# A change to a kernel

A Trainium2 kernel in Tile. Each change is traced through the code before it is run; then its result is given, and at the end why.

## The inputs

From the reference program:

~~~python
kernel_name = 'mk_prb_d1_jaxref_r8_73d949'
_drawn_inputs = setup_inputs
def setup_inputs(seed: int=0):
    np.random.seed(seed)
    _w = jnp.asarray
    def _L0_attn_setup():
        import jax, jax.numpy as jnp
        import numpy as np
        from math import sqrt
        ROPE_BASE = 6000.0
        def _rope_tables(seq_len, rope_dim, dtype):
            inv_freq = 1.0 / ROPE_BASE ** (jnp.arange(0, rope_dim, 2, dtype=jnp.float32) / rope_dim)
            t = jnp.arange(seq_len, dtype=jnp.float32)
            freqs = jnp.outer(t, inv_freq)
            emb = jnp.concatenate([freqs, freqs], axis=-1)
            return (jnp.cos(emb).astype(dtype), jnp.sin(emb).astype(dtype))
        def _rotate_half(x):
            x1, x2 = jnp.split(x, 2, axis=-1)
            return jnp.concatenate([-x2, x1], axis=-1)
        key = jax.random.key(seed)
        k1, k2, k3 = jax.random.split(key, 3)
        B, S, D = (2, 256, 128)
        H, DK = (16, 64)
        x = jax.random.normal(k1, (B, S, D), dtype=jnp.float32)
        W_qkv = jax.random.normal(k2, (3, H, DK, D), dtype=jnp.float32) * 0.02
        W_o = jax.random.normal(k3, (D, H * DK), dtype=jnp.float32) * 0.02
        return {'x': x, 'W_qkv': W_qkv, 'W_o': W_o}
    _L0_attn_in = _L0_attn_setup()
    def _L0_ffn_setup():
        import jax, jax.numpy as jnp
        import numpy as np
        TOP_K = 2
        key = jax.random.key(seed)
        ks = jax.random.split(key, 5)
        B, T, D, F, E = (2, 256, 128, 512, 8)
        x = jax.random.normal(ks[0], (B, T, D), dtype=jnp.float32)
        router_w = jax.random.normal(ks[1], (D, E + 1), dtype=jnp.float32) * 0.02
        router_b = jax.random.normal(ks[2], (E + 1,), dtype=jnp.float32) * 0.02
        w1 = jax.random.normal(ks[3], (E, D, F), dtype=jnp.float32) * 0.02
        w2 = jax.random.normal(ks[4], (E, F, D), dtype=jnp.float32) * 0.02
        return {'x': x, 'router_w': router_w, 'router_b': router_b, 'w1': w1, 'w2': w2}
    _L0_ffn_in = _L0_ffn_setup()
    _d = {'L0_attn_x': _L0_attn_in['x'], 'L0_attn_W_qkv': _L0_attn_in['W_qkv'], 'L0_attn_W_o': _L0_attn_in['W_o'], 'L0_ffn_router_w': _L0_ffn_in['router_w'], 'L0_ffn_router_b': _L0_ffn_in['router_b'], 'L0_ffn_w1': _L0_ffn_in['w1'], 'L0_ffn_w2': _L0_ffn_in['w2']}
    _x0 = _d['L0_attn_x']
    _d['L0_attn_x'] = jax.random.normal(jax.random.fold_in(jax.random.key(seed), 1), (32, 256, 128), dtype=_x0.dtype)
    del _x0
    return _d
def setup_inputs(seed=0):
    import zlib
    import numpy as np
    out = dict(_drawn_inputs(seed))
    spreads = {}
    factors = {'L0_ffn_router_b': 4.64,
     'L0_ffn_w1': 5.693,
     'L0_ffn_w2': 5.602,
     'L0_attn_W_qkv': 2.808,
     'L0_attn_W_o': 2.831}
    for name, (base, spread) in spreads.items():
        noise = np.random.default_rng([zlib.crc32(name.encode()), seed]).standard_normal(out[name].shape)
        drawn = base * np.exp(spread * noise) if base else spread * noise
        out[name] = jnp.asarray(drawn.astype(out[name].dtype))
    for name, factor in factors.items():
        out[name] = (out[name] * factor).astype(out[name].dtype)
    return out
~~~

## The kernel

This version passes the check below. Lines that stand in the diff are not repeated here, as marked.

~~~python
import math
from contextlib import ExitStack
import numpy as np
import concourse.bass as bass
import concourse.tile as tile
from concourse import mybir
from concourse.masks import make_identity
from concourse._compat import with_exitstack
F32 = mybir.dt.float32
F32R = mybir.dt.float32r
BF16 = mybir.dt.bfloat16
I32 = mybir.dt.int32
U32 = mybir.dt.uint32
AF = mybir.ActivationFunctionType
ALU = mybir.AluOpType
AX = mybir.AxisListType
PSUM = bass.MemoryType.PSUM
DRAM = bass.MemoryType.DRAM
P = 128
SEQ = 256
D = 128
H = 16
DK = 64
FF = 512
E = 8
E1 = 9
GT = 512
BLK = 512
BIG = 1.0e30
ROPE_BASE = 6000.0
def n_blocks(ntok):
    return 2 * ntok // BLK + E
@with_exitstack
def tile_attention_moe(
    ctx: ExitStack,
    tc: tile.TileContext,
    x: bass.AP,
    wqk: bass.AP,
    wv: bass.AP,
    wo: bass.AP,
    rw: bass.AP,
    rb: bass.AP,
    w1: bass.AP,
    w2: bass.AP,
    rope: bass.AP,
    mask: bass.AP,
    tri: bass.AP,
    iota: bass.AP,
    out: bass.AP,
):
    nc = tc.nc
    NB_, S_, D_ = x.shape
    NTOK = NB_ * S_
    NT = NTOK // P
    NG = NTOK // GT
    NBLK = n_blocks(NTOK)
    NSLOT = NBLK * BLK
    NJ = NTOK // BLK
    xf = x.rearrange("b s d -> (b s) d")
    of = out.rearrange("b s d -> (b s) d")
    def grp(ap, g):
        return ap[g * GT : (g + 1) * GT, :].rearrange("(n p) d -> p n d", p=P)
    dram = ctx.enter_context(tc.tile_pool(name="dram", bufs=1, space=DRAM))
    dr3 = ctx.enter_context(tc.tile_pool(name="dr3", bufs=3, space=DRAM))
    cp = ctx.enter_context(tc.tile_pool(name="cp", bufs=1))
    p1 = ctx.enter_context(tc.tile_pool(name="p1", bufs=1))
    p2 = ctx.enter_context(tc.tile_pool(name="p2", bufs=2))
    p3 = ctx.enter_context(tc.tile_pool(name="p3", bufs=3))
    p4 = ctx.enter_context(tc.tile_pool(name="p4", bufs=4))
    p6 = ctx.enter_context(tc.tile_pool(name="p6", bufs=6))
    psA = ctx.enter_context(tc.tile_pool(name="psA", bufs=2, space=PSUM))
    psS = ctx.enter_context(tc.tile_pool(name="psS", bufs=2, space=PSUM))
    psT = ctx.enter_context(tc.tile_pool(name="psT", bufs=2, space=PSUM))
    psO = ctx.enter_context(tc.tile_pool(name="psO", bufs=1, space=PSUM))
    psY = ctx.enter_context(tc.tile_pool(name="psY", bufs=1, space=PSUM))
    xnd = dram.tile([NTOK, D], F32, name="xnd")
    xnt = dram.tile([NG, P, 2, GT], F32, name="xnt")
    accd = dram.tile([NTOK, D], F32, name="accd")
# ... lines 79 to 92 stand in the diff
        nc.scalar.copy(hi, src)
        nc.vector.tensor_tensor(out=lo, in0=src, in1=hi.bitcast(F32), op=ALU.subtract)
    def mm3(ps, ah, al, bh, bl, first=True, last=True):
        nc.tensor.matmul(ps, ah, bh, start=first, stop=False)
        nc.tensor.matmul(ps, ah, bl, start=False, stop=False)
        nc.tensor.matmul(ps, al, bh, start=False, stop=last)
    NQK = 2 * 2 * 4 * P
    wqk_h = cp.tile([P, NQK], F32R, name="wqk_h")
    wqk_l = cp.tile([P, NQK], F32R, name="wqk_l")
    wv_h = cp.tile([P, H * DK], F32R, name="wv_h")
    wv_l = cp.tile([P, H * DK], F32R, name="wv_l")
    wo_h = cp.tile([P, 8, P], F32R, name="wo_h")
# ... lines 105 to 119 stand in the diff
        nc.vector.memset(rwt, 0.0)
# ... lines 121 to 127 stand in the diff
    iota_sb = cp.tile([P, NIO], F32, name="iota_sb")
    def route_constants():
        trit = p2.tile([P, P], F32, tag="trit", name="trit", bufs=1)
        nc.sync.dma_start(trit, tri)
        nc.vector.tensor_copy(tri_sb, trit)
        nc.vector.memset(ones_sb, 1.0)
        nc.sync.dma_start(iota_sb, iota)
    io_e = iota_sb[:, 0:E1]
    io_blk = iota_sb[:, 16 : 16 + NBLK]
# ... lines 137 to 159 stand in the diff
    def after(n, f):
        later.setdefault(now[0] + n, []).append(f)
    def run_later():
        for f in later.pop(now[0], []):
            f()
    def flush_later():
# ... lines 166 to 179 stand in the diff
        return xn
    def turn_x(g, xn):
        ps = psA.tile([P, GT], F32, tag="psA", name="ps_xt")
        for i in range(4):
            nc.tensor.transpose(ps[:, i * P : (i + 1) * P], xn[:, i, :], ident)
        hl = p2.tile([P, 2, GT], F32R, tag="xhl", name="xhl")
        split(hl[:, 0, :], hl[:, 1, :], ps)
        nc.sync.dma_start(xnt[g], hl.bitcast(F32))
        return hl
    def logits(g, hl):
        pl = psA.tile([P, 4, 128], F32, tag="psA", name="ps_lg")
        for i in range(4):
            mm3(pl[:, i, 0:16], hl[:, 0, i * P : (i + 1) * P], hl[:, 1, i * P : (i + 1) * P], rw_h, rw_l)
        nc.vector.tensor_tensor(
# ... lines 194 to 211 stand in the diff
            xs = []
            for k in range(2):
                wh, wl = wcols(q, k)
                ps = psA.tile([P, 2, SEQ], F32, tag="psA", name="ps_x")
                mm3(ps, wh, wl, hl[:, 0, :], hl[:, 1, :])
                a = p2.tile([P, 2, SEQ], F32, tag=f"ma{k}", name="ma", bufs=1)
                b = p2.tile([P, 2, SEQ], F32, tag=f"mb{k}", name="mb", bufs=1)
                nc.vector.tensor_tensor(out=a, in0=ps, in1=cosb, op=ALU.mult)
                nc.vector.tensor_tensor(out=b, in0=ps, in1=sinb, op=ALU.mult)
                xs.append((a, b))
            (x1c, x1s), (x2c, x2s) = xs
            v = lambda t: t[:, q, :].rearrange("p (a b) -> p a b", a=2)
            nc.gpsimd.tensor_tensor(out=v(st["r1"]), in0=x1c, in1=x2s, op=ALU.subtract)
            nc.gpsimd.tensor_tensor(out=v(st["r2"]), in0=x2c, in1=x1s, op=ALU.add)
        def keep(q):
            hl = st["hl"]
            for k in range(2):
                wh, wl = wcols(q, 2 + k)
                ps = psA.tile([P, GT], F32, tag="psA", name="ps_n")
                mm3(ps, wh, wl, hl[:, 0, :], hl[:, 1, :])
                nc.scalar.copy(st["n"][:, k, q, :], ps)
        def bounce():
            dq = st["dq"]
            f = lambda t: t.rearrange("p a b -> p (a b)")
            dv = dq.rearrange("h r a b -> h r (a b)")
            nc.sync.dma_start(dv[:, 0:16, :], f(st["r1"]))
            nc.sync.dma_start(dv[:, 16:32, :], f(st["r2"]))
            for k in range(2):
                nc.sync.dma_start(dv[4 * k : 4 * k + 4, 32:64, :], f(st["n"][:, k]))
            qk = [p6.tile([P, 2, GT], F32, tag="qk", name="qk") for _ in range(4)]
            src = dq.rearrange("(j w) r a b -> (w r) j a b", w=2)
            for j in range(4):
                nc.sync.dma_start(qk[j], src[:, j])
            st["qk"] = qk
            st["v"] = p2.tile([P, 4, 8 * DK], F32, tag="v", name="v")
        def val(i):
            hl = st["hl"]
            ps = psA.tile([P, 8 * DK], F32, tag="psA", name="ps_v")
            c = slice(hq * 8 * DK, (hq + 1) * 8 * DK)
            t = slice(i * P, (i + 1) * P)
            mm3(ps, hl[:, 0, t], hl[:, 1, t], wv_h[:, c], wv_l[:, c])
            nc.scalar.copy(st["v"][:, i, :], ps)
        steps = [
            lambda: (load(), rot(0)), lambda: rot(1), lambda: keep(0), lambda: (keep(1), bounce()),
            lambda: val(0), lambda: val(1), lambda: val(2), lambda: val(3),
        ]
        return st, steps
    ysum = {}
    class Step:
        pass
    def scores(p):
        qk, t0 = p.st["qk"][p.j], p.b * SEQ
        s = [psS.tile([P, 384], F32, tag="psS", name="ps_s") for _ in range(2)]
        for c in range(2):
            for w in range(2):
                r = slice(w * DK, (w + 1) * DK)
                o = s[w][:, 0:P] if c == 0 else s[w][:, P:384]
                nc.tensor.matmul(
                    o, qk[r, 0, t0 + c * P : t0 + (c + 1) * P], qk[r, 1, t0 : t0 + (c + 1) * P],
                    start=True, stop=True,
                )
        nm = p4.tile([P, 4], F32, tag="nm", name="nm")
        p.sm = p4.tile([P, 4], F32, tag="sm", name="sm")
        p.pr = []
        for w in range(2):
            e = p6.tile([P, 384], F32, tag="pr", name="pr")
            p.pr.append(e)
            for c in range(2):
                q = slice(0, P) if c == 0 else slice(P, 384)
                k = slice(2 * w + c, 2 * w + c + 1)
                nc.vector.tensor_tensor_reduce(
                    out=s[w][:, q], in0=s[w][:, q], in1=mask_sb[:, q], scale=-0.125, scalar=3.0e38,
                    op0=ALU.add, op1=ALU.min, accum_out=nm[:, k],
                )
                nc.scalar.activation(e[:, q], s[w][:, q], AF.Exp, bias=nm[:, k], scale=-1.0, accum_out=p.sm[:, k])
    def flip(p):
        rs = p4.tile([P, 4], F32, tag="rs", name="rs")
        nc.vector.reciprocal(rs, p.sm)
        p.et = []
        for w in range(2):
            e = p.pr[w]
            for c in range(2):
                q = slice(0, P) if c == 0 else slice(P, 384)
                nc.vector.tensor_scalar(
                    out=e[:, q], in0=e[:, q], scalar1=rs[:, 2 * w + c : 2 * w + c + 1], scalar2=None, op0=ALU.mult
                )
            pt = psT.tile([P, 384], F32, tag="psT", name="ps_t")
            for c in range(3):
                nc.tensor.transpose(pt[:, c * P : (c + 1) * P], e[:, c * P : (c + 1) * P], ident)
            et = p4.tile([P, 384], F32, tag="et", name="et")
            nc.scalar.copy(et, pt)
            p.et.append(et)
    def mix_in(p):
        st, j, b, t0 = p.st, p.j, p.b, p.b * SEQ
        if b == 0:
            st["o"] = psO.tile([P, GT], F32, tag="psO", name="ps_o")
        po, v = st["o"], st["v"]
        for w in range(2):
            et = p.et[w]
            oo = po[w * DK : (w + 1) * DK, t0 : t0 + SEQ]
            hc = (2 * j + w) * DK
            nc.tensor.matmul(oo, v[:, 2 * b, hc : hc + DK], et[:, 0:SEQ], start=True, stop=False)
            nc.tensor.matmul(oo[:, P:], v[:, 2 * b + 1, hc : hc + DK], et[:, SEQ:], start=False, stop=True)
        if b == 1:
            oh = p2.tile([P, GT], F32R, tag="oh", name="oh")
            ol = p2.tile([P, GT], F32R, tag="ol", name="ol")
            split(oh, ol, po)
            after(1, lambda: project(p.g, p.hq * 4 + j, oh, ol))
    def project(g, c, oh, ol):
        if c == 0:
            ysum[g] = psY.tile([P, GT], F32, tag="psY", name="ps_y")
        mm3(ysum[g], wo_h[:, c, :], wo_l[:, c, :], oh, ol, first=c == 0, last=c == 7)
        if c == 7:
            ys = p2.tile([P, GT], F32, tag="ys", name="ys")
            nc.scalar.copy(ys, ysum.pop(g))
            after(1, lambda: finish(g, ys))
    def finish(g, ys):
        ps = psA.tile([P, 4, P], F32, tag="psA", name="ps_at")
        for i in range(4):
            nc.tensor.transpose(ps[:, i, :], ys[:, i * P : (i + 1) * P], ident)
        xt = p3.tile([P, 4, D], F32, tag="xt", name="xt")
        nc.sync.dma_start(xt, grp(xf, g))
        nc.vector.tensor_tensor(out=xt, in0=xt, in1=ps, op=ALU.add)
        nc.sync.dma_start(grp(accd, g), xt)
    gate = cp.tile([P, NT, 2], F32, name="gate")
    gid = cp.tile([P, NT], F32, name="gid")
# ... lines 338 to 351 stand in the diff
            nc.sync.dma_start(t[:, 0, :], w1[e])
            nc.sync.dma_start(t[:, 1, :], w2[e])
            hl = p2.tile([P, 2, 2, FF], F32R, tag="wt", name="ehl")
# ... lines 355 to 449 stand in the diff
            if i == 0:
                box["xn"] = p2.tile([P, 4, D], F32, tag="xn", name="xn")
                nc.sync.dma_start(box["xn"], grp(xnd, g))
            t = g * 4 + i
            for c in range(2):
                ins = nc.gpsimd.indirect_dma_start(
                    out=xg[:, :], out_offset=bass.IndirectOffsetOnAxis(ap=slot[:, c, t : t + 1], axis=0),
                    in_=box["xn"][:, i, :], in_offset=None,
                )
                tc.declare_no_dep(ins.ins, group="scatter", reason="every row of xg is written once")
                tc.add_to_no_dep_group("scatter", ins.ins)
                tc.keep_in_program_order(ins)
        return [lambda i=i: one(i) for i in range(4)]
    def moe():
        wts, xbs, hls, hhs, pys = {}, {}, {}, {}, {}
        def fetch(j):
            wt = p2.tile([P, 2, 2, FF], F32R, tag=("wt", "wt", "v")[j % 3], name="wt")
            wts[j] = wt
            nc.gpsimd.indirect_dma_start(
                out=wt.bitcast(F32).rearrange("p a b c -> p (a b c)"), out_offset=None, in_=wsc[:, :],
                in_offset=bass.IndirectOffsetOnAxis(ap=bidx[:, j : j + 1], axis=0),
            )
        def fetch_x(j):
            xb = p2.tile([P, 4, D], F32, tag="xb", name="xb")
            nc.sync.dma_start(xb, xg[j * BLK : (j + 1) * BLK, :].rearrange("(n p) d -> p n d", p=P))
            xbs[j] = xb
        def turn(j):
            xb = xbs.pop(j)
            ps = psT.tile([P, BLK], F32, tag="psT", name="ps_xb")
            for i in range(4):
                nc.tensor.transpose(ps[:, i * P : (i + 1) * P], xb[:, i, :], ident)
            hl = p2.tile([P, 2, BLK], F32R, tag="xhl", name="xbl")
            split(hl[:, 0], hl[:, 1], ps)
            hls[j] = hl
        def front(j, f):
            wt, hl = wts[j], hls[j]
            fc = slice(f * P, (f + 1) * P)
            pool, tag = ((psA, "psA"), (psS, "psS"))[f % 2]
            ph = pool.tile([P, BLK], F32, tag=tag, name="ps_h")
            mm3(ph, wt[:, 0, 0, fc], wt[:, 1, 0, fc], hl[:, 0, :], hl[:, 1, :])
            hg = p2.tile([P, BLK], F32, tag="hg", name="hg")
            nc.scalar.activation(hg, ph, AF.Gelu)
            hh = p6.tile([P, 2, BLK], F32R, tag="qk", name="hh")
            nc.vector.tensor_copy(hh[:, 0], hg)
            nc.vector.tensor_tensor(out=hh[:, 1], in0=hg, in1=hh[:, 0].bitcast(F32), op=ALU.subtract)
            hhs[j, f] = hh
        def back(j, f):
            wt, hh = wts[j], hhs.pop((j, f))
            fc = slice(f * P, (f + 1) * P)
            if f == 0:
                pool, tag = ((psY, "psY"), (psO, "psO"))[j % 2]
                pys[j] = pool.tile([P, BLK], F32, tag=tag, name="ps_my")
            mm3(pys[j], wt[:, 0, 1, fc], wt[:, 1, 1, fc], hh[:, 0], hh[:, 1], first=f == 0, last=f == 3)
            if f == 3:
                ys = p2.tile([P, BLK], F32, tag="ys", name="mys")
                nc.scalar.copy(ys, pys.pop(j))
                pys[j] = ys
        def store(j):
            ys = pys.pop(j)
            pt = psT.tile([P, 4, P], F32, tag="psT", name="ps_yt")
            for i in range(4):
                nc.tensor.transpose(pt[:, i, :], ys[:, i * P : (i + 1) * P], ident)
            yt = p2.tile([P, 4, D], F32, tag="oh", name="yt")
            nc.scalar.copy(yt, pt)
            nc.sync.dma_start(yg[j * BLK : (j + 1) * BLK, :].rearrange("(n p) d -> p n d", p=P), yt)
        LAG = 3
        for j in range(min(3, NBLK)):
            fetch(j)
        fetch_x(0)
        fetch_x(1)
        turn(0)
        for i in range(4 * NBLK + LAG + 3):
            j, f = divmod(i, 4)
            if j < NBLK:
                if f == 1 and j + 2 < NBLK:
                    fetch_x(j + 2)
                if f == 1 and j + 1 < NBLK:
                    turn(j + 1)
                front(j, f)
            k = i - LAG
            if 0 <= k < 4 * NBLK:
                back(*divmod(k, 4))
                if k % 4 == 3 and k // 4 + 3 < NBLK:
                    fetch(k // 4 + 3)
            k -= 2
            if k >= 0 and k % 4 == 3:
                store(k // 4)
    def combine_steps(g):
        box = {}
        def one(i):
            if i == 0:
                box["xn"] = p2.tile([P, 4, D], F32, tag="xn", name="xn")
                nc.sync.dma_start(box["xn"], grp(xnd, g))
                box["ac"] = p3.tile([P, 4, D], F32, tag="xt", name="xt")
                nc.sync.dma_start(box["ac"], grp(accd, g))
                box["y"] = [p2.tile([P, 4, D], F32, tag=("xb", "hg")[c], name="yy") for c in range(2)]
            yy = box["y"]
            t = g * 4 + i
            for c in range(2):
                ins = nc.gpsimd.indirect_dma_start(
                    out=yy[c][:, i, :], out_offset=None, in_=yg[:, :],
                    in_offset=bass.IndirectOffsetOnAxis(ap=gslot[:, c, t : t + 1], axis=0),
                )
        def add(i):
            xn, ac, yy = box["xn"], box["ac"], box["y"]
            t = g * 4 + i
            for src, gt in ((xn, gid[:, t : t + 1]), (yy[0], gate[:, t, 0:1]), (yy[1], gate[:, t, 1:2])):
                nc.vector.scalar_tensor_tensor(
                    out=ac[:, i, :], in0=src[:, i, :], scalar=gt, in1=ac[:, i, :], op0=ALU.mult, op1=ALU.add
                )
            if i == 3:
# ... lines 561 to 578 stand in the diff
            for b in range(2):
                p = Step()
# ... lines 581 to 587 stand in the diff
            hl = turn_x(g, xn)
            after(2, lambda: logits(g, hl))
        after(2, second)
    def tick(i):
        if i < NF:
            p = flow[i]
            p.st = sts[p.u]
            scores(p)
        if todo:
            todo.pop(0)()
        if 0 <= i - 2 < NF:
            mix_in(flow[i - 2])
        run_later()
# ... lines 601 to 611 stand in the diff
        late += fetches
        lgrp += [g] * 4
        addq += adds
    nlate, nadd = 0, 0
    LAGC = 6
    for i in range(NF + 2):
        u, k = divmod(i, 8)
        if i == MID:
            flush_later()
            while early:
                f = early.pop(0)
# ... lines 623 to 630 stand in the diff
                f = early.pop(0)
                if f:
                    f()
        else:
            if nlate < len(late) and i >= 16 * (lgrp[nlate] + 1) + 8:
                late[nlate]()
                nlate += 1
            if nlate - nadd > LAGC:
                addq[nadd]()
                nadd += 1
        now[0] = i
        tick(i)
    flush_later()
    while nadd < len(addq):
        if nlate < len(late):
            late[nlate]()
            nlate += 1
        addq[nadd]()
        nadd += 1
_INS = ["x", "wqk", "wv", "wo", "rw", "rb", "w1", "w2", "rope", "mask", "tri", "iota"]
def constants(ntok):
    inv = (1.0 / np.float32(ROPE_BASE) ** (np.arange(0, 32, 2, dtype=np.float32) / np.float32(32))).astype(np.float32)
    ang = np.outer(np.arange(SEQ, dtype=np.float32), inv).astype(np.float32)
    rope = np.stack([np.cos(ang), np.sin(ang)]).astype(np.float32)
    rope = np.ascontiguousarray(np.tile(rope.transpose(2, 0, 1), (8, 1, 1)))
    dm = np.triu(np.full((P, P), -BIG, np.float32), 1)
    mask = np.concatenate([dm, np.zeros((P, P), np.float32), dm], axis=1)
    tri = np.triu(np.ones((P, P), np.float32), 1)
    nblk, nj = n_blocks(ntok), ntok // BLK
    row = np.zeros(16 + nblk + nj + 65, np.float32)
    row[:E1] = np.arange(E1)
    row[16 : 16 + nblk] = np.arange(nblk)
    row[16 + nblk : 16 + nblk + nj] = np.arange(nj) * BLK
    row[16 + nblk + nj : -1] = np.tril(np.ones((E, E), np.float32), -1).ravel()
    iota = np.tile(row, (P, 1)).astype(np.float32)
    iota[:, -1] = np.arange(P)
    return {"rope": rope, "mask": mask, "tri": tri, "iota": iota}
def layout(L0_attn_x, L0_attn_W_qkv, L0_attn_W_o, L0_ffn_router_w, L0_ffn_router_b, L0_ffn_w1, L0_ffn_w2):
    w = np.asarray(L0_attn_W_qkv)
# ... lines 670 to 676 stand in the diff
    d = {
        "x": L0_attn_x, "wqk": wqk, "wv": wv, "wo": wo, "rw": L0_ffn_router_w, "rb": L0_ffn_router_b,
        "w1": L0_ffn_w1, "w2": w2,
    }
    d = {k: np.ascontiguousarray(v) for k, v in d.items()}
    d.update(constants(L0_attn_x.shape[0] * L0_attn_x.shape[1]))
    return d
def kernel(**inputs):
    import concourse.bacc as bacc
    from concourse.bass_utils import run_bass_kernel_spmd
    data = layout(**inputs)
    nc = bacc.Bacc("TRN2", target_bir_lowering=False, num_devices=1)
    arrays, args = {}, []
    for name in _INS:
        a = data[name]
        arrays[f"in_{name}"] = a
        args.append(nc.dram_tensor(f"in_{name}", a.shape, mybir.dt.from_np(a.dtype), kind="ExternalInput").ap())
    shape = data["x"].shape
    args.append(nc.dram_tensor("out_0", shape, F32, kind="ExternalOutput").ap())
    with tile.TileContext(nc) as tc:
        tile_attention_moe(tc, *args)
    r = run_bass_kernel_spmd(nc, [arrays], core_ids=[0])
    return r.results[0]["out_0"]
~~~

## The check

Each version is built for the chip and then run in the instruction-level simulator with its race detector on. The run must end, and the outputs must be finite and agree with the reference within bounds. A version can fail by a data race, a semaphore race, a deadlock, NaN or inf, wrong values, a read of memory that it has not written, or a refusal by the build. The simulator fills memory that was never written with NaN and refuses most reads of bytes that still belong to an earlier tile. Tile gives a tile its slot at its first write; tiles of one tag take their slots in the order in which the code first writes them, while other ready work may be reordered; a deadlock over slots is found when the kernel is built.

## Change 1, to the kernel above

~~~diff
--- before.py
+++ after.py
@@ -79,14 +79,14 @@
     xg = dram.tile([NSLOT + NTOK, D], F32, name="xg")
     yg = dram.tile([NSLOT + P, D], F32, name="yg")
     wsc = dram.tile([E * P, 4 * FF], F32, name="wsc")
+    eps = cp.tile([P, 1], F32, name="eps")
+    nc.vector.memset(eps, 1e-5)
+    warm = cp.tile([P, 1], F32, name="warm")
+    nc.scalar.activation(warm, eps, AF.Sqrt)
     ident = cp.tile([P, P], F32, name="ident")
     make_identity(nc, ident)
     rope_sb = cp.tile([P, 2, SEQ], F32, name="rope_sb")
-    nc.sync.dma_start(rope_sb, rope)
     mask_sb = cp.tile([P, 384], F32, name="mask_sb")
-    nc.sync.dma_start(mask_sb, mask)
-    eps = cp.tile([P, 1], F32, name="eps")
-    nc.vector.memset(eps, 1e-5)
     cosb = rope_sb[:, 0:1, :].to_broadcast([P, 2, SEQ])
     sinb = rope_sb[:, 1:2, :].to_broadcast([P, 2, SEQ])
     def split(hi, lo, src):
@@ -105,15 +105,16 @@
     wo_l = cp.tile([P, 8, P], F32R, name="wo_l")
     rw_h = cp.tile([P, 16], F32R, name="rw_h")
     rw_l = cp.tile([P, 16], F32R, name="rw_l")
-    def load_split(hi, lo, src, n):
+    def load_split(hi, lo, src):
+        n = src.shape[1]
+        t = p2.tile([P, 1024], F32, tag="wt", name="wtmp")
+        nc.sync.dma_start(t[:, :n], src)
         for c in range(0, n, 512):
-            m = min(512, n - c)
-            t = p2.tile([P, 512], F32, tag="hg", name="wtmp")
-            nc.sync.dma_start(t[:, :m], src[:, c : c + m])
-            split(hi[:, c : c + m], lo[:, c : c + m], t[:, :m])
-    def weights_first():
-        load_split(wqk_h, wqk_l, wqk, NQK)
-        load_split(wv_h, wv_l, wv, H * DK)
+            d = slice(c, min(n, c + 512))
+            split(hi[:, d], lo[:, d], t[:, d])
+    def wqk_half(hq):
+        c = slice(hq * 1024, (hq + 1) * 1024)
+        load_split(wqk_h[:, c], wqk_l[:, c], wqk[:, c])
     rwt = cp.tile([P, 16], F32, name="rwt")
     rbb = cp.tile([P, E1], F32, name="rbb")
     def weights_rest():
@@ -121,7 +122,7 @@
         nc.sync.dma_start(rwt[:, :E1], rw)
         split(rw_h, rw_l, rwt)
         nc.sync.dma_start(rbb, rb.partition_broadcast(P))
-        load_split(wo_h.rearrange("p a b -> p (a b)"), wo_l.rearrange("p a b -> p (a b)"), wo, H * DK)
+        load_split(wo_h.rearrange("p a b -> p (a b)"), wo_l.rearrange("p a b -> p (a b)"), wo)
     tri_sb = cp.tile([P, P], BF16, name="tri_sb")
     ones_sb = cp.tile([P, P], BF16, name="ones_sb")
     NIO = iota.shape[1]
@@ -137,23 +138,20 @@
     io_thr = iota_sb[:, 16 + NBLK : 16 + NBLK + NJ]
     io_p = iota_sb[:, NIO - 1 : NIO]
     io_tri = iota_sb[:, NIO - 65 : NIO - 1]
-    mean = cp.tile([P, NT], F32, name="mean")
     rstd = cp.tile([P, NT], F32, name="rstd")
-    def stats(g0, g1):
-        n = (g1 - g0) * 4
-        mv = p1.tile([P, NT, 2], F32, tag="mv", name="mv")
-        for g in range(g0, g1):
-            xt = p3.tile([P, 4, D], F32, tag="xt", name="xt")
-            nc.sync.dma_start(xt, grp(xf, g))
-            for i in range(4):
-                bs = p4.tile([P, 6], F32, tag="bs", name="bs")
-                nc.vector.bn_stats(out=bs, in_=xt[:, i, :])
-                nc.vector.bn_aggr(out=mv[:, g * 4 + i, :], in_=bs)
+    mv = cp.tile([P, NT, 2], F32, name="mv")
+    def moments(g):
+        xt = p3.tile([P, 4, D], F32, tag="xt", name="xt")
+        nc.sync.dma_start(xt, grp(xf, g))
+        for i in range(4):
+            bs = p4.tile([P, 6], F32, tag="bs", name="bs")
+            nc.vector.bn_stats(out=bs, in_=xt[:, i, :])
+            nc.vector.bn_aggr(out=mv[:, g * 4 + i, :], in_=bs)
+        return xt
+    def spread(g0, g1):
         sl = slice(g0 * 4, g1 * 4)
-        nc.vector.tensor_copy(mean[:, sl], mv[:, sl, 0])
-        sd = p1.tile([P, NT], F32, tag="sd", name="sd")
-        nc.scalar.activation(sd[:, sl], mv[:, sl, 1], AF.Sqrt, bias=eps)
-        nc.vector.reciprocal(rstd[:, sl], sd[:, sl])
+        nc.scalar.activation(rstd[:, sl], mv[:, sl, 1], AF.Sqrt, bias=eps)
+        nc.vector.reciprocal(rstd[:, sl], rstd[:, sl])
     lg = cp.tile([P, NT, E1], F32, name="lg")
     later = {}
     now = [0]
@@ -166,14 +164,15 @@
         while later:
             now[0] += 1
             run_later()
-    def norm(g):
-        xt = p3.tile([P, 4, D], F32, tag="xt", name="xt")
-        nc.sync.dma_start(xt, grp(xf, g))
+    def norm(g, xt=None):
+        if xt is None:
+            xt = p3.tile([P, 4, D], F32, tag="xt", name="xt")
+            nc.sync.dma_start(xt, grp(xf, g))
         xn = p2.tile([P, 4, D], F32, tag="xn", name="xn")
         for i in range(4):
             t = g * 4 + i
             nc.vector.tensor_scalar(
-                out=xn[:, i, :], in0=xt[:, i, :], scalar1=mean[:, t : t + 1], scalar2=rstd[:, t : t + 1],
+                out=xn[:, i, :], in0=xt[:, i, :], scalar1=mv[:, t, 0:1], scalar2=rstd[:, t : t + 1],
                 op0=ALU.subtract, op1=ALU.mult,
             )
         nc.sync.dma_start(grp(xnd, g), xn)
@@ -194,18 +193,20 @@
             out=lg[:, g * 4 : g * 4 + 4, :], in0=pl[:, :, 0:E1],
             in1=rbb.unsqueeze(1).to_broadcast([P, 4, E1]), op=ALU.add,
         )
-    def proj_steps(g, hq):
+    def proj_steps(g, hq, ready=None):
         st = {}
         def load():
-            hl = p2.tile([P, 2, GT], F32R, tag="xhl2", name="xhl2")
-            nc.sync.dma_start(hl.bitcast(F32), xnt[g])
+            hl = ready
+            if hl is None:
+                hl = p2.tile([P, 2, GT], F32R, tag="xhl2", name="xhl2")
+                nc.sync.dma_start(hl.bitcast(F32), xnt[g])
             st["hl"] = hl
             st["dq"] = dr3.tile([8, DK, 2, GT], F32, tag="dq", name="dq")
             st["r1"] = p2.tile([P, 2, GT], F32, tag="r1", name="r1")
             st["r2"] = p2.tile([P, 2, GT], F32, tag="r2", name="r2")
             st["n"] = p1.tile([P, 2, 2, GT], F32, tag="nn", name="nn")
         def wcols(q, k):
-            c = ((q * 2 + hq) * 4 + k) * P
+            c = ((hq * 2 + q) * 4 + k) * P
             return wqk_h[:, c : c + P], wqk_l[:, c : c + P]
         def rot(q):
             hl = st["hl"]
@@ -338,14 +339,19 @@
     slot = cp.tile([P, 2, NT], I32, name="slot")
     gslot = cp.tile([P, 2, NT], I32, name="gslot")
     bidx = cp.tile([P, NBLK], I32, name="bidx")
-    def zero_fill():
-        z = p1.tile([P, D], F32, tag="zz", name="zz")
-        nc.vector.memset(z, 0.0)
-        n = NSLOT // P
-        for i in range(0, n, 8):
-            ins = nc.gpsimd.dma_start(xg[i * P : (i + 8) * P, :].rearrange("(n p) d -> p n d", p=P), z.unsqueeze(1).to_broadcast([P, 8, D]))
+    zero = cp.tile([P, D], F32, name="zero")
+    def zero_step(i):
+        def f():
+            if i == 0:
+                nc.vector.memset(zero, 0.0)
+                ins = nc.sync.dma_start(yg[NSLOT:, :], zero)
+                tc.keep_in_program_order(ins)
+            ins = nc.sync.dma_start(
+                xg[i * 8 * P : (i + 1) * 8 * P, :].rearrange("(n p) d -> p n d", p=P),
+                zero.unsqueeze(1).to_broadcast([P, 8, D]),
+            )
             tc.keep_in_program_order(ins)
-        nc.gpsimd.dma_start(yg[NSLOT:, :], z)
+        return f
     def expert_step(e):
         def f():
             t = p2.tile([P, 2, FF], F32, tag="wt", name="ewt")
@@ -355,95 +361,127 @@
             split(hl[:, 0], hl[:, 1], t)
             nc.sync.dma_start(wsc[e * P : (e + 1) * P, :], hl.bitcast(F32).rearrange("p a b c -> p (a b c)"))
         return f
-    def route():
+    rt = {}
+    def route_softmax(g0, g1):
+        n = (g1 - g0) * 4
+        sl = slice(g0 * 4, g1 * 4)
+        B3 = [P, n, E1]
+        lv = lg[:, sl, :]
+        r = p2.tile([P, NT], F32, tag="r_a", name="r_a")
+        nc.vector.tensor_reduce(out=r[:, :n], in_=lv, axis=AX.X, op=ALU.max)
+        nc.vector.tensor_tensor(out=lv, in0=lv, in1=r[:, :n].unsqueeze(2).to_broadcast(B3), op=ALU.subtract)
+        nc.scalar.activation(lv, lv, AF.Exp)
+        def second():
+            q = p2.tile([P, NT], F32, tag="r_a", name="r_b")
+            nc.vector.tensor_reduce(out=q[:, :n], in_=lv, axis=AX.X, op=ALU.add)
+            nc.vector.reciprocal(q[:, :n], q[:, :n])
+            nc.vector.tensor_tensor(out=lv, in0=lv, in1=q[:, :n].unsqueeze(2).to_broadcast(B3), op=ALU.mult)
+        after(1, second)
+    tix = cp.tile([P, 2, NT], F32, name="tix")
+    def route_top(g):
+        tv = p2.tile([P, 4, 8], F32, tag="r_tv", name="r_tv")
+        ti = p2.tile([P, 4, 8], U32, tag="r_ti", name="r_ti")
+        for i in range(4):
+            pv = lg[:, g * 4 + i, :]
+            nc.vector.max(out=tv[:, i, :], in_=pv)
+            nc.vector.max_index(out=ti[:, i, :], in_max=tv[:, i, :], in_values=pv)
+        sl = slice(g * 4, g * 4 + 4)
+        nc.vector.tensor_copy(gate[:, sl, :], tv[:, :, 0:2])
+        nc.vector.tensor_copy(tix[:, :, sl], ti[:, :, 0:2].rearrange("p a b -> p b a"))
+    def route_steps():
         B3 = [P, NT, E1]
         n3 = NT * E1
-        big = [p2.tile([P, 4 * FF], F32, tag="wt", name="r_big") for _ in range(2)]
-        view = lambda k, i: big[k][:, i * n3 : (i + 1) * n3].rearrange("p (a b) -> p a b", b=E1)
-        mx = p1.tile([P, NT], F32, tag="r_a", name="r_a")
-        nc.vector.tensor_reduce(out=mx, in_=lg, axis=AX.X, op=ALU.max)
-        pb = view(0, 0)
-        nc.vector.tensor_tensor(out=pb, in0=lg, in1=mx.unsqueeze(2).to_broadcast(B3), op=ALU.subtract)
-        nc.scalar.activation(pb, pb, AF.Exp)
-        sm = p1.tile([P, NT], F32, tag="r_a", name="r_s")
-        nc.vector.tensor_reduce(out=sm, in_=pb, axis=AX.X, op=ALU.add)
-        nc.vector.reciprocal(sm, sm)
-        nc.vector.tensor_tensor(out=pb, in0=pb, in1=sm.unsqueeze(2).to_broadcast(B3), op=ALU.mult)
-        tv = p2.tile([P, NT, 8], F32, tag="xb", name="r_tv")
-        ti = p2.tile([P, NT, 8], U32, tag="hg", name="r_ti")
-        for t in range(NT):
-            nc.vector.max(out=tv[:, t, :], in_=pb[:, t, :])
-            nc.vector.max_index(out=ti[:, t, :], in_max=tv[:, t, :], in_values=pb[:, t, :])
-        nc.vector.tensor_copy(gate, tv[:, :, 0:2])
-        ix = p1.tile([P, 2, NT], F32, tag="r_ix", name="r_ix")
-        for c in range(2):
-            nc.vector.tensor_copy(ix[:, c, :], ti[:, :, c])
-        oh = [view(0, 1), view(0, 2)]
-        for c in range(2):
+        ns = {}
+        def view(k, i):
+            return ns["big"][k][:, i * n3 : (i + 1) * n3].rearrange("p (a b) -> p a b", b=E1)
+        def s0():
+            ns["big"] = [p2.tile([P, 4 * FF], F32, tag="wt", name="r_big") for _ in range(2)]
+            ns["oh"] = oh = [view(0, 1), view(0, 2)]
+            for c in range(2):
+                nc.vector.tensor_tensor(
+                    out=oh[c], in0=tix[:, c, :].unsqueeze(2).to_broadcast(B3),
+                    in1=io_e.unsqueeze(1).to_broadcast(B3), op=ALU.is_equal,
+                )
+        def s1():
+            oh = ns["oh"]
+            t0 = p2.tile([P, NT], F32, tag="r_a", name="r_t0")
+            nc.vector.tensor_tensor(out=gid, in0=oh[0][:, :, E], in1=gate[:, :, 0], op=ALU.mult)
+            nc.vector.tensor_tensor(out=t0, in0=oh[1][:, :, E], in1=gate[:, :, 1], op=ALU.mult)
+            nc.vector.tensor_tensor(out=gid, in0=gid, in1=t0, op=ALU.add)
+            ns["m"] = p1.tile(B3, BF16, tag="r_m", name="r_m")
+            nc.vector.tensor_tensor(out=ns["m"], in0=oh[0], in1=oh[1], op=ALU.add)
+        HT = min(32, NT)
+        def count(dst, lhs):
+            def f():
+                for a in range(0, NT, HT):
+                    ps = psA.tile([P, HT, E1], F32, tag="psA", name="ps_r")
+                    nc.tensor.matmul(ps, lhs, ns["m"][:, a : a + HT, :], start=True, stop=True)
+                    nc.vector.tensor_copy(view(*dst)[:, a : a + HT, :], ps)
+            return f
+        def scan(k, i):
+            def f():
+                cur = ns.get("cur", view(0, 0))
+                nxt = view(1, 1 + i)
+                nc.vector.tensor_copy(nxt[:, 0:k, :], cur[:, 0:k, :])
+                nc.vector.tensor_tensor(out=nxt[:, k:, :], in0=cur[:, k:, :], in1=cur[:, : NT - k, :], op=ALU.add)
+                ns["cur"] = nxt
+            return f
+        def s2():
+            pre, cur, tot = view(1, 0), ns["cur"], view(0, 0)
+            nc.vector.tensor_tensor(out=pre, in0=pre, in1=cur, op=ALU.add)
+            nc.vector.tensor_tensor(out=pre, in0=pre, in1=tot, op=ALU.subtract)
+        def s3():
+            cnt = ns["cur"][:, NT - 1, 0:E]
+            cmp_ = p1.tile([P, E, NJ], F32, tag="r_cmp", name="r_cmp")
             nc.vector.tensor_tensor(
-                out=oh[c], in0=ix[:, c, :].unsqueeze(2).to_broadcast(B3),
-                in1=io_e.unsqueeze(1).to_broadcast(B3), op=ALU.is_equal,
+                out=cmp_, in0=cnt.unsqueeze(2).to_broadcast([P, E, NJ]),
+                in1=io_thr.unsqueeze(1).to_broadcast([P, E, NJ]), op=ALU.is_gt,
             )
-        t0 = p1.tile([P, NT], F32, tag="r_a", name="r_t0")
-        nc.vector.tensor_tensor(out=gid, in0=oh[0][:, :, E], in1=gate[:, :, 0], op=ALU.mult)
-        nc.vector.tensor_tensor(out=t0, in0=oh[1][:, :, E], in1=gate[:, :, 1], op=ALU.mult)
-        nc.vector.tensor_tensor(out=gid, in0=gid, in1=t0, op=ALU.add)
-        m = p1.tile(B3, BF16, tag="r_m", name="r_m")
-        nc.vector.tensor_tensor(out=m, in0=oh[0], in1=oh[1], op=ALU.add)
-        pre = view(1, 0)
-        tot = pb
-        HT = min(32, NT)
-        for dst, lhs in ((pre, tri_sb), (tot, ones_sb)):
-            for a in range(0, NT, HT):
-                ps = psA.tile([P, HT, E1], F32, tag="psA", name="ps_r")
-                nc.tensor.matmul(ps, lhs, m[:, a : a + HT, :], start=True, stop=True)
-                nc.vector.tensor_copy(dst[:, a : a + HT, :], ps)
-        cum = [view(1, 1), view(1, 2)]
-        cur, k, i = tot, 1, 0
+            nb = p1.tile([P, E], F32, tag="r_nb", name="r_nb")
+            nc.vector.tensor_reduce(out=nb, in_=cmp_, axis=AX.X, op=ALU.add)
+            c2 = p1.tile([P, E, E], F32, tag="r_c2", name="r_c2")
+            nc.vector.tensor_tensor(
+                out=c2, in0=nb.unsqueeze(1).to_broadcast([P, E, E]),
+                in1=io_tri.rearrange("p (a b) -> p a b", a=E), op=ALU.mult,
+            )
+            beg = p1.tile([P, E], F32, tag="r_beg", name="r_beg")
+            end = p1.tile([P, E], F32, tag="r_end", name="r_end")
+            nc.vector.tensor_reduce(out=beg, in_=c2, axis=AX.X, op=ALU.add)
+            nc.vector.tensor_tensor(out=end, in0=beg, in1=nb, op=ALU.add)
+            base = p1.tile([P, E1], F32, tag="r_base", name="r_base")
+            nc.vector.memset(base, float(NSLOT))
+            nc.vector.tensor_scalar(out=base[:, 0:E], in0=beg, scalar1=float(BLK), scalar2=None, op0=ALU.mult)
+            ns["base"], ns["end"] = base, end
+        def s4():
+            pre = view(1, 0)
+            nc.vector.tensor_tensor(out=pre, in0=pre, in1=ns["base"].unsqueeze(1).to_broadcast(B3), op=ALU.add)
+        def s5(c):
+            def f():
+                oh = ns["oh"][c]
+                t0 = p2.tile([P, NT], F32, tag="r_a", name="r_t0")
+                nc.vector.tensor_tensor(out=oh, in0=oh, in1=view(1, 0), op=ALU.mult)
+                nc.vector.tensor_reduce(out=t0, in_=oh, axis=AX.X, op=ALU.add)
+                nc.vector.tensor_copy(slot[:, c, :], t0)
+                nc.vector.tensor_scalar(out=t0, in0=t0, scalar1=float(NSLOT), scalar2=None, op0=ALU.min)
+                nc.vector.tensor_copy(gslot[:, c, :], t0)
+            return f
+        def s6():
+            be = ns["big"][0][:, 3 * n3 : 3 * n3 + NBLK * E].rearrange("p (a b) -> p a b", b=E)
+            nc.vector.tensor_tensor(
+                out=be, in0=io_blk.unsqueeze(2).to_broadcast([P, NBLK, E]),
+                in1=ns["end"].unsqueeze(1).to_broadcast([P, NBLK, E]), op=ALU.is_ge,
+            )
+            ej = p1.tile([P, NBLK], F32, tag="r_ej", name="r_ej")
+            nc.vector.tensor_reduce(out=ej, in_=be, axis=AX.X, op=ALU.add)
+            nc.vector.tensor_scalar(out=ej, in0=ej, scalar1=float(E - 1), scalar2=float(P), op0=ALU.min, op1=ALU.mult)
+            nc.vector.tensor_scalar(out=ej, in0=ej, scalar1=io_p, scalar2=None, op0=ALU.add)
+            nc.vector.tensor_copy(bidx, ej)
+        out_ = [s0, s1, count((1, 0), tri_sb), count((0, 0), ones_sb)]
+        k, i = 1, 0
         while k < NT:
-            nxt = cum[i]
-            nc.vector.tensor_copy(nxt[:, 0:k, :], cur[:, 0:k, :])
-            nc.vector.tensor_tensor(out=nxt[:, k:, :], in0=cur[:, k:, :], in1=cur[:, : NT - k, :], op=ALU.add)
-            cur, k, i = nxt, 2 * k, 1 - i
-        nc.vector.tensor_tensor(out=pre, in0=pre, in1=cur, op=ALU.add)
-        nc.vector.tensor_tensor(out=pre, in0=pre, in1=tot, op=ALU.subtract)
-        cnt = cur[:, NT - 1, 0:E]
-        cmp_ = p1.tile([P, E, NJ], F32, tag="r_cmp", name="r_cmp")
-        nc.vector.tensor_tensor(
-            out=cmp_, in0=cnt.unsqueeze(2).to_broadcast([P, E, NJ]),
-            in1=io_thr.unsqueeze(1).to_broadcast([P, E, NJ]), op=ALU.is_gt,
-        )
-        nb = p1.tile([P, E], F32, tag="r_nb", name="r_nb")
-        nc.vector.tensor_reduce(out=nb, in_=cmp_, axis=AX.X, op=ALU.add)
-        c2 = p1.tile([P, E, E], F32, tag="r_c2", name="r_c2")
-        nc.vector.tensor_tensor(
-            out=c2, in0=nb.unsqueeze(1).to_broadcast([P, E, E]),
-            in1=io_tri.rearrange("p (a b) -> p a b", a=E), op=ALU.mult,
-        )
-        beg = p1.tile([P, E], F32, tag="r_beg", name="r_beg")
-        end = p1.tile([P, E], F32, tag="r_end", name="r_end")
-        nc.vector.tensor_reduce(out=beg, in_=c2, axis=AX.X, op=ALU.add)
-        nc.vector.tensor_tensor(out=end, in0=beg, in1=nb, op=ALU.add)
-        base = p1.tile([P, E1], F32, tag="r_base", name="r_base")
-        nc.vector.memset(base, float(NSLOT))
-        nc.vector.tensor_scalar(out=base[:, 0:E], in0=beg, scalar1=float(BLK), scalar2=None, op0=ALU.mult)
-        nc.vector.tensor_tensor(out=pre, in0=pre, in1=base.unsqueeze(1).to_broadcast(B3), op=ALU.add)
-        for c in range(2):
-            nc.vector.tensor_tensor(out=oh[c], in0=oh[c], in1=pre, op=ALU.mult)
-            nc.vector.tensor_reduce(out=t0, in_=oh[c], axis=AX.X, op=ALU.add)
-            nc.vector.tensor_copy(slot[:, c, :], t0)
-            nc.vector.tensor_scalar(out=t0, in0=t0, scalar1=float(NSLOT), scalar2=None, op0=ALU.min)
-            nc.vector.tensor_copy(gslot[:, c, :], t0)
-        be = big[0][:, 3 * n3 : 3 * n3 + NBLK * E].rearrange("p (a b) -> p a b", b=E)
-        nc.vector.tensor_tensor(
-            out=be, in0=io_blk.unsqueeze(2).to_broadcast([P, NBLK, E]),
-            in1=end.unsqueeze(1).to_broadcast([P, NBLK, E]), op=ALU.is_ge,
-        )
-        ej = p1.tile([P, NBLK], F32, tag="r_ej", name="r_ej")
-        nc.vector.tensor_reduce(out=ej, in_=be, axis=AX.X, op=ALU.add)
-        nc.vector.tensor_scalar(out=ej, in0=ej, scalar1=float(E - 1), scalar2=float(P), op0=ALU.min, op1=ALU.mult)
-        nc.vector.tensor_scalar(out=ej, in0=ej, scalar1=io_p, scalar2=None, op0=ALU.add)
-        nc.vector.tensor_copy(bidx, ej)
+            out_.append(scan(k, i))
+            k, i = 2 * k, 1 - i
+        return out_ + [s2, s3, s4, s5(0), s5(1), s6]
     def scatter_steps(g):
         box = {}
         def one(i):
@@ -561,18 +599,24 @@
                 nc.sync.dma_start(grp(of, g), ac)
         return [lambda i=i: one(i) for i in range(4)], [lambda i=i: add(i) for i in range(4)]
     ctx.enter_context(tc.manual_schedule(engines={mybir.EngineType.PE}))
-    stats(0, 1)
-    weights_first()
-    hl0 = turn_x(0, norm(0))
+    x0 = moments(0)
+    spread(0, 1)
+    wqk_half(0)
+    nc.sync.dma_start(rope_sb, rope)
+    hl0 = turn_x(0, norm(0, x0))
     units = [(g, hq) for g in range(NG) for hq in range(2)]
     sts, todo = {}, []
-    sts[0], steps = proj_steps(*units[0])
-    for f in steps:
+    sts[0], steps = proj_steps(*units[0], ready=hl0)
+    for f in steps[:4]:
         f()
+    nc.sync.dma_start(mask_sb, mask)
+    load_split(wv_h, wv_l, wv)
+    for f in steps[4:]:
+        f()
+    wqk_half(1)
+    sts[1], todo = proj_steps(*units[1], ready=hl0)
     weights_rest()
     logits(0, hl0)
-    if NG > 1:
-        stats(1, NG)
     flow = []
     for u, (g, hq) in enumerate(units):
         for j in range(4):
@@ -581,7 +625,7 @@
                 p.u, p.g, p.hq, p.j, p.b = u, g, hq, j, b
                 flow.append(p)
     NF = len(flow)
-    MID = NF // 2 + 2
+    MID = 5 * NF // 8 + 2
     def norm_flow(g):
         xn = norm(g)
         def second():
@@ -601,11 +645,18 @@
         if 0 <= i - 1 < NF:
             flip(flow[i - 1])
     early = []
-    for g in range(1, NG):
-        early += [lambda g=g: norm_flow(g), None, None]
-    early += [route_constants, zero_fill, None] + [expert_step(e) for e in range(E)] + [route, None, None, None, None]
+    bounds = [1, 3, 6, 10, NG]
+    for a, b in zip(bounds, bounds[1:]):
+        early += [lambda g=g: moments(g) for g in range(a, b)]
+        early.append(lambda a=a, b=b: spread(a, b))
+        for g in range(a, b):
+            early += [lambda g=g: norm_flow(g), None]
+    early += [None, None, lambda: route_softmax(0, NG // 2), None, lambda: route_softmax(NG // 2, NG), None]
+    tops = [lambda g=g: route_top(g) for g in range(NG)]
+    early += tops + route_steps() + [None]
     for g in range(NG):
         early += scatter_steps(g)
+    side = [expert_step(e) for e in range(E)] + [route_constants] + [zero_step(i) for i in range(NSLOT // P // 8)]
     late, lgrp, addq = [], [], []
     for g in range(NG):
         fetches, adds = combine_steps(g)
@@ -623,8 +674,10 @@
                 if f:
                     f()
             moe()
-        if k == 0 and u + 1 < len(units):
+        if k == 0 and 0 < u < len(units) - 1:
             sts[u + 1], todo = proj_steps(*units[u + 1])
+        if i < MID and side and i >= 20 and i % 2 == 0:
+            side.pop(0)()
         if i < MID:
             n = -(-len(early) // (MID - i))
             for _ in range(n):
@@ -670,7 +723,7 @@
     qk = w[:2].reshape(2, 2, 8, DK, D)
     parts = [qk[:, :, :, 0:16], qk[:, :, :, 16:32], qk[:, :, 0:4, 32:64], qk[:, :, 4:8, 32:64]]
     qk = np.stack([p.reshape(2, 2, P, D) for p in parts], axis=2)
-    wqk = qk.reshape(2 * 2 * 4 * P, D).T
+    wqk = qk.transpose(1, 0, 2, 3, 4).reshape(2 * 2 * 4 * P, D).T
     wv = w[2].reshape(H * DK, D).T
     wo = np.asarray(L0_attn_W_o).T.reshape(8, P, D).transpose(1, 0, 2).reshape(P, 8 * D)
     w2 = np.asarray(L0_ffn_w2).reshape(E, 4, P, D).transpose(0, 2, 1, 3).reshape(E, P, 4 * D)
~~~

### Trace

1. The hunks, in order.
   - `eps` moves up, `warm` is new, and the `rope_sb` and `mask_sb` loads move.
   - `load_split` stages 1024 columns in tag `wt`. `wqk_half` replaces `weights_first`.
   - `mean`/`stats` become `mv` (cp), `moments` and `spread`; `norm` may take a loaded `xt`.
   - `proj_steps` takes `ready`, and `wcols` and `layout` reorder the columns.
   - `zero_fill` on gpsimd becomes `zero_step` on sync.
   - `route` splits into `route_softmax` (in place on `lg`), `route_top`, `tix` and `route_steps`.
   - The preamble is reordered, `MID` changes, `early` is rebuilt, and `side` is new.

2. Constants: NTOK = 8192, NT = 64, NG = 16, NBLK = 32 + 8 = 40, NSLOT = 20480, 32 units, NF = 256, `MID = 5 * NF // 8 + 2` = 162.

3. Early writes. `eps` is memset before `warm` and every `spread` read it. `warm` is never read. `rope_sb` is loaded before `steps[:4]` runs `rot`, and `mask_sb` before the first `scores`. `wv` is split before `steps[4:]` runs `val`. `rbb` and `rw_h` come from `weights_rest()`, which precedes `logits(0, hl0)`. Each read has an earlier writer.

4. Columns. After the stack, `qk` is (q, hq, 4, P, D). `transpose(1, 0, 2, 3, 4)` makes it (hq, q, k, P, D), so the block is (hq·2+q)·4+k, exactly the new `wcols`. `wqk_half(hq)` fills hq·1024 to +1024: half 0 before unit 0, half 1 before unit 1's steps start at tick 0. The weights match.

5. Statistics. `moments(g)` writes `mv[:, 4g..4g+3, :]`. `spread` takes the square root of variance plus eps into `rstd`, then an in-place reciprocal of the same elements. `norm` reads `mv[:, t, 0:1]`, a [P,1] fp32 operand sharing dtype with `rstd`, as the Trainium skill's VectorE page asks of two pointer scalars. `mean` has no remaining reader.

6. Length of `early`: bounds [1,3,6,10,16] give 15 moments, 4 spreads and 30 norm entries = 49. Six more reach 55, 16 tops reach 71, 4+6+6 route steps reach 87, a None reaches 88, and 64 scatters reach 152. `-(-152 // 162)` = 1 and stays 1, so entry m runs at i = m.

7. Is `xnt[g]` written before it is loaded? `norm_flow(1)` is entry 3 with now = 2, so `turn_x` runs at tick 4; unit 2 loads at i = 8. `norm_flow(3)` is entry 11, `turn_x` at 12; unit 6 loads at 40. `norm_flow(15)` is entry 47, `turn_x` at 48, logits at tick 50. All come before their reads.

8. Are all logits present at softmax? Entry 51 handles groups 0–7 and entry 53 groups 8–15, both after tick 50. Their `second` functions run at ticks 51 and 53, before tops from 55. `lg` then holds the probabilities, and nothing writes it again.

9. Can `hl0` block the `xhl` tag? Unit 1 keeps `hl0` alive until `val(3)` at tick 7. The tag has two slots; `turn_x(1)` takes the other at tick 4, and its readers are the `xnt[1]` DMA and `logits(1)` at tick 6. `turn_x(2)` also comes in tick 6, after `logits(1)` in `later[6]` because that entry was appended in tick 4. So a slot frees there. Even if the tile had to take `hl0`'s slot, its transposes occupy one `psA` buffer, `pl` releases the other after its VectorE add, and `val(3)` on PE can run. No PE instruction between them needs the new `hl`; `logits(2)` is at tick 8. No cycle appears.

10. Tag `wt`. The four preamble stages are consumed by splits. `side` starts at i = 20 on even i: experts at 20–34, `route_constants` at 36, twenty zero steps at 38–76. `s0` takes both `wt` slots at 71 and `s6` ends at 86, with only zero steps beside it, which use no `wt`. First writes go `big[0]` in `s0`, then `big[1]` in `count((1, 0), ...)`, the creation order. `fetch` follows at 162.

11. Route views. n3 = 576. `oh` is at 576 and 1152 of `big[0]`; `be` starts at 1728 and has 320 elements, ending at 2048 = 4·FF. `tot` at (0,0) is now first written by `count((0, 0), ones_sb)` before `scan(1, 0)`. Scans k = 1..32 alternate views (1,1) and (1,2), so source and destination never coincide. `pre` is (1,0). `io_e` arrives at i = 36, long before 71. `tix[:, :, sl]` and the rearranged `ti` are both [P,2,4]. Each `psA` tile holds 288 fp32, within one bank.

12. Zero fill. 20 steps × 1024 rows = 20480 = NSLOT, all before the first scatter at 88. `zero` is memset in the same call that first reads it. Could scatter overtake these DMAs, now on another queue? `declare_no_dep(ins.ins, group="scatter")` names only that group, and the zero DMAs are never added, so the tracked dependence remains. The second scatter of entry 88 is kept in program order on gpsimd behind the first, which has waited for the zero writes. The DMA page gives no order between queues; the dependence carries it. A broadcast source is permitted there.

13. The point of `moe()`. At i = 162, u = 20 and k = 2. `mix_in` has reached flow[159], the end of unit 19 and so of g = 9; `flush_later` finishes its `project` and `finish`, freeing `psY`. Unit 20's `psO` tile is not yet written. Its `v` takes one slot, and unit 21's is first written only at k = 4, so `fetch(2)` has the other. Of six `qk` slots at least two are free for `hh`. No held slot waits on PE work behind `moe`.

14. Combine. Group g's `finish` runs by about 16g+19 and its fetch needs i ≥ 16g+24; the leftovers follow `flush_later()`. `accd` and `yg` precede their reads. Unit creation `0 < u < len(units) - 1` covers units 2–31, with 0 and 1 in the preamble.

15. Space. Removing `mean`, `sd`, `zz`, the p1 `mv` and `r_ix` balances most of `zero`, `mv` and `tix`; `r_tv`, `r_ti` and a doubled `r_a` add a few hundred bytes. The growth is small.

16. Weighing: no certain fault emerged. The riskiest new access is the scatter into `xg` after zero DMAs on the sync queue, closed by those DMAs standing outside the "scatter" group. Next is `hl0` held into tick 7, closed by the other `xhl` slot and a free `psA` buffer. The forecast is that the check is met.

Verdict before the run: it passes the check (chance of passing: 84 in 100).

### Result

The version passed the check.

## Why change 1 passed

A near version deadlocked:

~~~text
DeadlockException: Deadlock detected!
Tile xn_6783 (needed by I-6784, InstDMACopy from kernel.py::490) is waiting for a slot of tag 'xn' (without tag= or offset=, a tile's tag is its name) of pool 'p2' (bufs=2); all of that tag's slots are held by xn_6284, xn_6561.
Tile ehl_5296 (needed by I-5297, InstTensorCopy from kernel.py::93) is waiting for a slot of tag 'wt' of pool 'p2' (bufs=2); all of that tag's slots are held by ewt_5293, r_big_5240.
Tile xt_9069 (needed by I-9070, InstDMACopy from kernel.py::334) is waiting for a slot of tag 'xt' (without tag= or offset=, a tile's tag is its name) of pool 'p3' (bufs=3); all of that tag's slots are held by xt_6047, xt_7049, xt_8059.
[cut]
~~~

From that version to this one:

~~~diff
--- before.py
+++ after.py
@@ -657,5 +657,5 @@
     for g in range(NG):
         early += scatter_steps(g)
-    side = [route_constants] + [zero_step(i) for i in range(NSLOT // P // 8)] + [expert_step(e) for e in range(E)]
+    side = [expert_step(e) for e in range(E)] + [route_constants] + [zero_step(i) for i in range(NSLOT // P // 8)]
     late, lgrp, addq = [], [], []
     for g in range(NG):
~~~

The riskiest place is tag `wt`, two slots in `p2`, shared by `ewt`, `ehl` and the two `r_big` tiles. `big[0]` gets its slot in `s0`, early entry 71, and is read until `s6`, entry 86. `big[1]` gets its slot at its first write, `count((1, 0), tri_sb)`, entry 73. No other `wt` tile may be first written in between and then need a second slot. The line that ensures this is `side = [expert_step(e) for e in range(E)] + [route_constants] + ...`: with one pop every second i from 20, experts run at i = 20 to 34. From 71 to 86 only zero steps, without `wt`, remain.

In the near version `route_constants` and twenty zero steps came first, so experts ran at i = 62 to 76. The one at 72 (e = 5, likely the one in the message) falls between `s0` and the first write of `big[1]`. The message shows `ewt_5293` and `r_big_5240` holding both slots while `ehl_5296` waits. `ewt` is freed only once split into `ehl`; `r_big_5240` is freed only after route steps that need `big[1]`, which queues behind `ehl`. The `xn` and `xt` waits are likely downstream. The deciding rule, a slot at first write and in code order within a tag, comes from the statement of the check and fits the message.

On a chip. No chip run of this version is shown, and a pass in the simulator leaves that open.

The trace in hindsight. Step 10 decided it: experts at 20 to 34, `s0` at 71, `s6` at 86, no `wt` user beside them. Its "`s0` takes both `wt` slots at 71" is false: only `big[0]` is written there, and `big[1]` takes its slot at 73, as the same step later says. That gap is where the near version broke.

Step 15's "balances most of" is false: `mean`, `sd`, `zz`, `mv` and `r_ix` gave back 2048 bytes per partition against 1536 for `zero`, `mv` and `tix`. Step 13's "No held slot waits on PE work behind `moe`" is false as written: unit 20's `v` and the `qk` tiles for its later `j` are read by PE only in ticks after `moe`; what holds is that `moe` can run on the slots left over.

Step 16 ranked the scatter and `hl0` above `wt`. Step 12's reading of the "scatter" group rests on the call's name; the pass settles that the race detector finds nothing there, and the build settles step 9's slots.

To carry over. When steps sharing a two-slot tag are moved to other loop trips, compute each step's trip and check that no two-tile step lands between the first writes of another pair that stays live across later steps.
